# A change to a kernel

A Trainium2 kernel in raw Bass. Each change is traced through the code before it is run; then its result is given, and at the end why.

## The inputs

From the reference program:

~~~python
kernel_name = 'mk_conv_attn_hybrid_d2_conv_nhwc256_f9d7fa'
~~~

The reference program's inputs, by name, type and shape:

~~~text
x: float32 [4, 56, 56, 256]
L0_conv_Wq: float32 [256, 32]
L0_conv_bq: float32 [32]
L0_conv_Wk: float32 [256, 32]
L0_conv_bk: float32 [32]
L0_conv_Wv: float32 [256, 256]
L0_conv_bv: float32 [256]
L0_conv_rpb: float32 [8, 13, 13]
L0_conv_Wp: float32 [256, 256]
L0_conv_bp: float32 [256]
L1_attn_w_qkv: float32 [256, 768]
L1_attn_b_qkv: float32 [768]
L1_attn_w_out: float32 [256, 256]
L1_attn_b_out: float32 [256]
L1_ffn_gate_w: float32 [256, 8]
L1_ffn_gate_b: float32 [8]
L1_ffn_w1: float32 [8, 256, 1024]
L1_ffn_b1: float32 [8, 1024]
L1_ffn_w2: float32 [8, 1024, 256]
L1_ffn_b2: float32 [8, 256]
~~~

## The kernel

This version passes the check below. Parts that the changes do not touch are left out, as marked.

~~~python
from contextlib import ExitStack
import numpy as np
import concourse.bass as bass
from concourse import mybir
F32 = mybir.dt.float32
F32R = mybir.dt.float32r
U32 = mybir.dt.uint32
U8 = mybir.dt.uint8
ALU = mybir.AluOpType
ACT = mybir.ActivationFunctionType
AX_X = mybir.AxisListType.X
B, H, W, C = 4, 56, 56, 256
N = H * W
T = B * N
TT = 112
NT = N // TT
GW = 4 * TT
NG = N // GW
CC = C // 128
NH, HD, LR = 8, 32, 4
K7 = 7
RPB = 2 * K7 - 1
SUB = W // K7
HT = N // NH
ROW_BLOCKS, COL_BLOCKS = 4, 7
KEYS, CHUNK, CHUNK_FROM = 280, 98, (0, 98, 182)
KEY_ROW = (0, 11, 25, 36)
KEY_COL = (0, 5, 13, 21, 29, 37, 42)
# ... lines 29 to 34 left out
KT = (N + 127) // 128
KTAIL = N - 128 * (KT - 1)
# ... lines 37 to 40 left out
        self.eng, self.sem, self.base, self.n = eng, sem, base, 0
# ... lines 42 to 52 left out
def layer0_project(nc, A, S):
    sems = []
    with ExitStack() as ctx:
        def sb(name, shape, dt=F32):
            return ctx.enter_context(nc.sbuf_tensor("p0_" + name, shape, dt))
        def sem(name):
            sems.append(nc.alloc_semaphore("p0_" + name))
            return sems[-1]
# ... lines 61 to 64 left out
        idn = sb("idn", [TT, TT])
# ... lines 66 to 73 left out
        xT = sb("xT", [128, 2, CC, N])
        stats = sb("stats", [128, CC, NG, 6])
        mv = sb("mv", [128, CC, 2])
        gm = sb("gm", [128, CC])
        dd = sb("dd", [128, CC])
        vv = sb("vv", [128, CC])
        rstd = sb("rstd", [128, CC])
        qkh = sb("qkh", [64, N], F32R)
        qkl = sb("qkl", [64, N], F32R)
        vs = sb("vs", [98, 8, 4 * C])
        idle = sb("idle", [128, 2])
        far = sb("far", [128, 9 * KEYS])
        rp = sb("rp", [NH * RPB, RPB])
        rn = sb("rn", [NH * RPB, RPB])
        PS = ctx.enter_context(nc.psum_tensor("p0_ps", [128, 8, 512], F32))
        consts, prepared, turned, copied = sem("consts"), sem("prepared"), sem("turned"), sem("copied")
        loaded = [[sem("loaded%d%d" % (k, h)) for h in range(2)] for k in range(2)]
# ... lines 91 to 103 stand in the diff
            pool.wait_ge(filled, 2)
            for h in range(2):
                pool.wait_ge(loaded[0][h], 16)
            pool.dma_start(S["toeplitz"].rearrange("c s r w -> (c s) (r w)"), far[0:3 * SUB, 0:NH * RPB * 14])\
                .then_inc(tables_written, 16)
            for h in range(NH):
                pool.dma_start(S["bias"][h].rearrange("o p f -> p o f"),
                               far[0:TT, :].rearrange("p (o f) -> p o f", o=9)).then_inc(tables_written, 16)
            pool.wait_ge(tables_written, 16 * (NH + 1))
            for c in range(3):
                tc = COL_CASE.index(c)
                for s in range(SUB):
                    j = SUB * tc + s
                    w0 = window_start(j, W)
                    at = w0 - KEY_COL[tc]
                    pool.dma_start(S["toeplitz"][c, s, :, at:at + K7], rn[:, w0 - j + K7 - 1:w0 - j + 2 * K7 - 1])\
                        .then_inc(tables_written, 16)
            pool.wait_ge(tables_written, 16 * (NH + 1 + 3 * SUB))
            for rk in range(3):
                rb = ROW_CASE.index(rk)
                for i in range(14):
                    r = 14 * rb + i
                    w0 = window_start(r, H)
                    at, dr = 14 * (w0 - KEY_ROW[rb]), w0 - r + K7 - 1
                    for c in range(3):
                        src = S["toeplitz"][c].rearrange("s (h r) w -> h s (r w)", h=NH)[:, :, 14 * dr:14 * (dr + K7)]
                        pool.dma_start(S["bias"][:, 3 * rk + c, SUB * i:SUB * i + SUB, at:at + 14 * K7], src)\
                            .then_inc(tables_written, 16)
            pool.wait_ge(tables_written, 16 * (NH + 1 + 3 * SUB + 9 * 14))
        @block.sync
        def _(sp):
            def load(b):
                if b >= 2:
                    sp.wait_ge(turned, UNITS * (b - 1))
                for h, (j0, j1) in enumerate(HALVES):
                    sp.dma_start(xs[:, b % 2, j0:j1, :], A["x"][b, TT * j0:TT * j1, :].rearrange("(j p) c -> p j c", p=TT))\
                      .then_inc(loaded[b % 2][h], 16)
            def store_qk(b):
# ... lines 142 to 160 stand in the diff
            for dst, src in ((blk[:, :], A["group_mean"]),
                             (raw[:, :, 0:32], A["Wq0"].rearrange("(c p) n -> p c n", p=128)),
                             (raw[:, :, 32:64], A["Wk0"].rearrange("(c p) n -> p c n", p=128)),
                             (wv[:, :, :], A["Wv0"].rearrange("(c p) n -> p c n", p=128)),
                             (sqk[:, :], A["qk_scale"]),
                             (bvb[:, :], A["bv0"].rearrange("(a n) -> a n", a=1).to_broadcast([TT, C]))):
                sp.dma_start(dst, src).then_inc(consts, 16)
            for qk, src in enumerate((A["bq0"], A["bk0"])):
                for c in range(LR):
                    at = 32 * qk + SUB * c
                    sp.dma_start(bqk[at:at + SUB, :], src.rearrange("(s c a) -> c s a", c=LR, a=1)[c],
                                 allow_slow_non_contiguous=True).then_inc(consts, 16)
            load(1)
            for b in range(B):
                if b + 2 < B:
                    load(b + 2)
# ... lines 177 to 184 stand in the diff
                g, c = divmod(k, CC)
                if k == 0:
                    pe.wait_ge(loaded[b % 2][0], 16 * (b // 2 + 1))
                if k == CC * 4:
                    pe.wait_ge(loaded[b % 2][1], 16 * (b // 2 + 1))
                if b * UNITS + k >= 2:
                    pe.wait_ge(copied, b * UNITS + k - 1)
                for u in range(4):
                    last = pe.transpose(PS[:, TURN + k % 2, TT * u:TT * u + TT], xs[:, b % 2, 4 * g + u, 128 * c:128 * c + 128],
                                        idn[:, :])
                last.then_inc(turned, 1)
            def group(b, w):
                pe.wait_ge(stat, b * 2 + w + 1)
                pe.matmul(PS[:, MEAN, CC * w:CC * w + CC], blk[:, :], (mv[:, :, 0], vv[:, :])[w], start=True, stop=True)\
# ... lines 199 to 207 left out
            def value(b, j):
# ... lines 209 to 212 left out
                tok = HT * (4 * g + hh) + 98 * m
# ... lines 214 to 217 left out
            pe.wait_ge(consts, CONSTS)
# ... lines 219 to 223 left out
            for b in range(B):
                pe.wait_ge(normed, CC * (b + 1))
                for n in range(ITEMS):
# ... lines 227 to 229 left out
                        value(b, n - NG)
                    if b + 1 < B:
                        if n % 2 == 1 and n < 2 * UNITS:
                            turn(b + 1, n // 2)
                        if n == 30:
                            group(b + 1, 0)
                        if n == 32:
                            group(b + 1, 1)
        @block.scalar
        def _(act):
            def take_turned(b, k):
                g, c = divmod(k, CC)
                act.wait_ge(turned, b * UNITS + k + 1)
                act.activation(xT[:, b % 2, c, GW * g:GW * g + GW], PS[:, TURN + k % 2, 0:GW], ACT.Copy).then_inc(copied, 1)
# ... lines 244 to 250 stand in the diff
            for k in range(UNITS):
                take_turned(0, k)
            root(act, rstd[:, :], spread, rooted, 1)
            act.wait_ge(prepared, PREPARED)
            for b in range(B):
                for n in range(ITEMS):
                    if n < NG:
                        high_of(b, n)
                    if b + 1 < B:
                        if n % 2 == 1 and n < 2 * UNITS:
                            take_turned(b + 1, n // 2)
                        if n == 33:
                            root(act, rstd[:, :], spread, rooted, b + 2)
        @block.vector
        def _(dve):
# ... lines 266 to 277 left out
            def spreads(b):
                dve.wait_ge(grouped, b * 2 + 1)
                ch.after(dve.tensor_copy(gm[:, :], PS[:, MEAN, 0:CC]))
                ch.after(dve.tensor_tensor(dd[:, :], mv[:, :, 0], gm[:, :], ALU.subtract))
                ch.after(dve.tensor_tensor(dd[:, :], dd[:, :], dd[:, :], ALU.mult))
                dve.tensor_tensor(vv[:, :], dd[:, :], mv[:, :, 1], ALU.add).then_inc(stat, 1)
            def variances(b):
                dve.wait_ge(grouped, b * 2 + 2)
                dve.tensor_scalar(rstd[:, :], PS[:, MEAN, CC:2 * CC], 1e-5, None, ALU.add).then_inc(spread, 1)
            def invert(b):
                dve.wait_ge(rooted, b + 1)
                ch.after(dve.reciprocal(rstd[:, :], rstd[:, :]))
            def normalise(b, c):
                dve.tensor_scalar(xT[:, b % 2, c, :], xT[:, b % 2, c, :], gm[:, c:c + 1], rstd[:, c:c + 1],
                                  ALU.subtract, ALU.mult).then_inc(normed, 1)
# ... lines 293 to 306 stand in the diff
                                  bvb[0:98, :].rearrange("p (s d) -> p s d", d=HD), ALU.add).then_inc(v_read, 1)
            dve.memset(idle[:, :], 0.0)
            dve.memset(far[:, :], FAR).then_inc(filled, 1)
            dve.wait_ge(rpb_loaded, 16)
            dve.tensor_scalar(rn[:, :], rp[:, :], -1.0, None, ALU.mult).then_inc(filled, 1)
            for k in range(UNITS):
                collect(0, k)
            means(0)
            spreads(0)
            variances(0)
            dve.wait_ge(consts, CONSTS)
            for c in range(CC):
                for qk in range(2):
                    cols = slice(32 * qk, 32 * qk + 32)
                    dve.tensor_scalar(wqk[:, c, cols].rearrange("p (c s) -> p c s", s=SUB),
                                      raw[:, c, cols].rearrange("p (s c) -> p c s", c=LR),
                                      (-HD ** -0.5, 1.0)[qk], None, ALU.mult).then_inc(prepared, 1)
# ... lines 324 to 328 left out
            for b in range(B):
                for n in range(ITEMS):
# ... lines 331 to 334 left out
                    if b + 1 < B:
# ... lines 336 to 343 left out
                        if n == 34:
                            invert(b + 1)
                        if n in (35, 36):
                            normalise(b + 1, n - 35)
    nc.clear_and_free_semaphores(sems)
    nc.all_engine_barrier()
def layer0_attend(nc, A, S):
    sems = []
    with ExitStack() as ctx:
        def sb(name, shape, dt=F32):
            return ctx.enter_context(nc.sbuf_tensor("n0_" + name, shape, dt))
        def sem(name):
            sems.append(nc.alloc_semaphore("n0_" + name))
            return sems[-1]
# ... lines 358 to 364 stand in the diff
        idn = sb("idn", [TT, TT])
        bias = sb("bias", [TT, 4, 9, KEYS])
        qn = sb("qn", [128, SUB, HT])
        kn = sb("kn", [128, SUB, HT])
        qp = sb("qp", [128, NBLK, TT], F32R)
        kp = sb("kp", [128, H, W], F32R)
        vt = sb("vt", [CHUNK, 2, COL_BLOCKS, 3, 128])
        sm = sb("sm", [TT, 4, KEYS])
        RP = 16
        P = sb("P", [TT, RP, KEYS])
        PTs = sb("PTs", [CHUNK, 8, 3 * TT])
        mx = sb("mx", [TT, 8])
        rs = sb("rs", [TT, 8])
        rc = sb("rc", [TT, 8])
# ... lines 379 to 384 stand in the diff
        normed, turned, copied = sem("normed"), sem("turned"), sem("copied")
        mixed, out_read, stored = sem("mixed"), sem("out_read"), sem("stored")
        def since(eng, semaphore, it, each, k):
            if it * each + k > 0:
                eng.wait_ge(semaphore, it * each + k)
        def turn_bank(m):
            return PT + m % 3
        def bank_free_at(m):
            return m - 3 if m >= 3 else (U - 1, U - 3, U - 2)[m] - U
        block = ctx.enter_context(nc.Block())
        @block.sync
# ... lines 396 to 404 stand in the diff
                    at = slice(14 * KEY_ROW[rb] + CHUNK_FROM[m] + skip, 14 * KEY_ROW[rb] + CHUNK_FROM[m] + CHUNK)
                    sp.dma_start(vt[skip:CHUNK, rb % 2, :, m, :], S["vw"][b, g][:, at, :].rearrange("x p d -> p x d"))\
                      .then_inc(v_loaded[rb % 2], 16)
            def load_bias(g, rk):
                for hh in range(4):
                    sp.dma_start(bias[:, hh, 3 * rk:3 * rk + 3, :],
                                 S["bias"][4 * g + hh, 3 * rk:3 * rk + 3].rearrange("o p f -> p o f"))\
                      .then_inc(bias_loaded[rk], 16)
            def store(g, b, it, rb):
                sp.wait_ge(out_read, it * NBLK + 7 * (rb + 1))
                since(sp, stored, it, 4 * 16, 16 * rb)
                at = slice(14 * W * rb, 14 * W * (rb + 1))
                sp.dma_start(S["y0T"][b * 2 + g][:, at], yT[:, at]).then_inc(stored, 16)
            def body(it):
                g, b = divmod(it, B)
                before = divmod(it - 1, B) if it > 0 else None
                after = divmod(it + 1, B) if it < ITS - 1 else None
                for rb in range(ROW_BLOCKS):
                    since(sp, mixed, it, NBLK, 7 * rb)
                    if rb < ROW_BLOCKS - 1:
                        load_values(g, b, rb + 1)
                    elif after is not None:
                        load_values(after[0], after[1], 0)
                    if rb > 0:
                        store(g, b, it, rb - 1)
                    elif before is not None:
                        store(*before, it - 1, ROW_BLOCKS - 1)
                    if rb == 0 and after is not None:
                        sp.wait_ge(placed, it * 8 + 8)
                        load_qk(*after)
                    if it == B - 1 and rb == 1:
                        load_bias(1, 0)
                    if it == B - 1 and rb == 3:
# ... lines 438 to 448 stand in the diff
                body(it)
            store(1, B - 1, ITS - 1, ROW_BLOCKS - 1)
            sp.wait_ge(stored, ITS * ROW_BLOCKS * 16)
        @block.gpsimd
        def _(pool):
            def place(it, rb):
                r0, r1 = PIECES[rb]
                pool.tensor_copy(qp[:, COL_BLOCKS * rb:COL_BLOCKS * (rb + 1), :].rearrange("p x (i s) -> p x i s", s=SUB),
                                 qn[:, :, 98 * rb:98 * (rb + 1)].rearrange("p s (i x) -> p x i s", x=COL_BLOCKS))\
                    .then_inc(placed, 1)
                pool.tensor_copy(kp[:, r0:r1, :].rearrange("p i (x s) -> p (i x) s", s=SUB),
                                 kn[:, :, 7 * r0:7 * r1].rearrange("p s y -> p y s")).then_inc(placed, 1)
            pool.memset(kn[:, :, :], 0.0).then_inc(zeroed, 1)
            pool.wait_ge(loaded, NLOAD)
            for rb in range(ROW_BLOCKS):
                place(0, rb)
            for it in range(1, ITS):
                pool.wait_ge(loaded, (it + 1) * NLOAD)
# ... lines 467 to 470 left out
        def _(pe):
            def scores(it, n):
                rb, tc = divmod(n, COL_BLOCKS)
# ... lines 474 to 476 left out
                for hh in range(4):
                    rows = slice(32 * hh, 32 * hh + 16)
                    pe.matmul(PS[0:TT, hh, 0:KEYS].rearrange("p (r c) -> p r c", c=14), qp[rows, n, :],
                              kp[rows, KEY_ROW[rb]:KEY_ROW[rb] + 20, KEY_COL[tc]:KEY_COL[tc] + 14],
                              start=True, stop=True).then_inc(scored, 1)
            def turn(it, n):
                for hh in range(4):
                    m = 4 * n + hh
                    since(pe, copied, it, U, bank_free_at(m) + 1)
                    pe.matmul(PS[0:TT, turn_bank(m), 384:384 + TT], idn[:, :], idn[:, :], start=True, stop=True)
                    pe.wait_ge(normed, it * U + m + 1)
                    for c, k0 in enumerate(CHUNK_FROM):
                        last = pe.transpose(PS[0:CHUNK, turn_bank(m), TT * c:TT * c + TT], P[:, m % RP, k0:k0 + CHUNK],
                                            idn[:, :])
                    last.then_inc(turned, 1)
            def mix(it, n):
                rb, tc = divmod(n, COL_BLOCKS)
# ... lines 494 to 497 left out
                for c in range(3):
                    for hh in range(4):
                        last = pe.matmul(PS[32 * hh:32 * hh + 32, OUT, 0:TT], vt[:, rb % 2, tc, c, 32 * hh:32 * hh + 32],
                                         PTs[:, (4 * n + hh) % 8, TT * c:TT * c + TT], start=(c == 0), stop=(c == 2))
                last.then_inc(mixed, 1)
            def body(it, first):
                for n in range(NBLK):
                    scores(it, n)
                    if n >= 2:
                        turn(it, n - 2)
                    elif not first:
                        turn(it - 1, NBLK - 2 + n)
                    if n >= 3:
                        mix(it, n - 3)
# ... lines 512 to 518 stand in the diff
            mix(ITS - 1, NBLK - 3)
            turn(ITS - 1, NBLK - 1)
            mix(ITS - 1, NBLK - 2)
            mix(ITS - 1, NBLK - 1)
        @block.vector
        def _(dve):
            def maxima(it, n):
                rb, tc = divmod(n, COL_BLOCKS)
                case = 3 * ROW_CASE[rb] + COL_CASE[tc]
                for hh in range(4):
                    m = 4 * n + hh
                    since(dve, exped, it, U, m - 3)
                    dve.wait_ge(scored, it * U + m + 1)
                    dve.tensor_tensor_reduce(out=sm[:, hh, :], in0=PS[0:TT, hh, 0:KEYS], in1=bias[:, hh, case, :],
                                             scale=1.0, scalar=3.0e38, op0=ALU.add, op1=ALU.min,
# ... lines 534 to 542 left out
            def read_out(it, n):
                rb, tc = divmod(n, COL_BLOCKS)
# ... lines 545 to 547 left out
                dve.tensor_copy(yT[:, 14 * W * rb:14 * W * (rb + 1)].rearrange("p (i c) -> p i c", c=W)[:, :, 8 * tc:8 * tc + 8],
                                PS[:, OUT, 0:TT].rearrange("p (i s) -> p i s", s=SUB)).then_inc(out_read, 1)
            def body(it, first, fresh):
                for n in range(NBLK):
                    if fresh and n in (0, 7, 21):
                        dve.wait_ge(bias_loaded[(0, 7, 21).index(n)], (it // B + 1) * 64)
                    if n >= 4:
                        read_out(it, n - 4)
                    elif not first:
                        read_out(it - 1, NBLK - 4 + n)
                    maxima(it, n)
                    if n >= 1:
                        normalise(it, n - 1, 0)
                    elif not first:
                        normalise(it - 1, NBLK - 1, 0)
                    if n >= 1:
                        normalise(it, n - 1, 1)
# ... lines 565 to 571 stand in the diff
                normalise(ITS - 1, NBLK - 1, pair)
            for n in range(NBLK - 4, NBLK):
                read_out(ITS - 1, n)
        @block.scalar
        def _(act):
            def exponential(it, m):
                act.wait_ge(maxed, it * U + m + 1)
                since(act, turned, it, U, m - RP + 1)
                act.activation(P[:, m % RP, :], sm[:, m % 4, :], ACT.Exp, bias=mx[:, m % 8:m % 8 + 1], scale=-1.0,
                               accum_out=rs[:, m % 8:m % 8 + 1]).then_inc(exped, 1)
            def copy_turned(it, m):
                if m % 4 == 0:
                    since(act, mixed, it, NBLK, m // 4 - 1)
                act.wait_ge(turned, it * U + m + 1)
                act.activation(PTs[:, m % 8, :], PS[0:CHUNK, turn_bank(m), 0:3 * TT], ACT.Copy).then_inc(copied, 1)
# ... lines 587 to 600 left out
def layer0_output(nc, A, S):
    with ExitStack() as ctx:
        def sb(name, shape, dt=F32):
            return ctx.enter_context(nc.sbuf_tensor("o0_" + name, shape, dt))
        def sem(name):
            return ctx.enter_context(nc.semaphore("o0_" + name))
        QB = 4
        G = B * NG
        RL, RT, RS = 4, 4, 3
        idn = sb("idn", [TT, TT])
# ... lines 611 to 624 left out
        vs = sb("vs", [TT, RS, 4, C])
# ... lines 626 to 628 left out
        consts, scaled = sem("consts"), sem("scaled")
        loaded = [sem("loaded%d" % k) for k in range(RL)]
# ... lines 631 to 640 left out
        def _(sp):
            def load(k):
# ... lines 643 to 647 left out
                at = slice(GW * g, GW * g + GW)
                sp.dma_start(yT[:, k % RL, :, :], S["y0T"][2 * b:2 * b + 2, :, at].rearrange("c p n -> p c n"))\
                  .then_inc(loaded[k % RL], 16)
                sp.dma_start(ts[:, k % RT, :, :], A["x"][b, at, :].rearrange("(j p) c -> p j c", p=TT))\
                  .then_inc(loaded[k % RL], 16)
# ... lines 653 to 657 left out
            def store_qkv(k):
                b, g = divmod(k, NG)
                at = slice(GW * g, GW * g + GW)
                for q in range(QB):
                    sp.wait_ge(qk_split, QB * k + q + 1)
                    for part, src in ((0, high), (1, low)):
                        sp.dma_start(S["q1" if q < 2 else "k1"][part, b * 2 + q % 2, :, at],
                                     src[:, k % RS, q, :].bitcast(F32)).then_inc(qkv_stored[k % RS], 16)
                sp.wait_ge(v_read, 2 * k + 2)
                for g2 in range(2):
                    sp.dma_start(S["v1"][b * 2 + g2, at, :].rearrange("(j p) d -> p j d", p=TT),
                                 vs[:, k % RS, :, 128 * g2:128 * g2 + 128]).then_inc(qkv_stored[k % RS], 16)
            for dst, src in ((idn[:, :], A["eye"][0:TT, 0:TT]),
                             (wp[:, :, :], A["Wp0"].rearrange("(c p) n -> p c n", p=128)),
                             (bpb[:, :], A["bp0"].rearrange("(a n) -> a n", a=1).to_broadcast([TT, C]))):
                sp.dma_start(dst, src).then_inc(consts, 16)
            load(0)
            sp.dma_start(wqkv[:, :, :], A["w_qkv"].rearrange("(c p) n -> p c n", p=128)).then_inc(consts, 16)
            sp.dma_start(bqk[:, :], A["b_qkv"][0:2 * C].rearrange("(q p) -> p q", p=128),
                         allow_slow_non_contiguous=True).then_inc(consts, 16)
            sp.dma_start(bvb[:, :], A["b_qkv"][2 * C:3 * C].rearrange("(a n) -> a n", a=1).to_broadcast([TT, C]))\
              .then_inc(consts, 16)
# ... lines 680 to 693 left out
        def _(pool):
            pool.wait_ge(consts, 96)
# ... lines 696 to 698 left out
            for k in range(G):
                pool.wait_ge(loaded[k % RL], 32 * (k // RL + 1))
# ... lines 701 to 703 left out
        def _(pe):
            def project(k):
                pe.wait_ge(loaded[k % RL], 32 * (k // RL + 1))
# ... lines 707 to 716 left out
            def turn(k):
                pe.wait_ge(normed, 4 * k + 4)
                for c in range(CC):
                    if k >= 1:
                        pe.wait_ge(copied, CC * (k - 1) + c + 1)
                    for u in range(4):
                        last = pe.transpose(PS[:, TURN + c, TT * u:TT * u + TT], xn[:, k % 2, u, 128 * c:128 * c + 128],
                                            idn[:, :])
# ... lines 725 to 746 left out
            pe.wait_ge(consts, 96)
# ... lines 748 to 781 left out
        def _(dve):
            ch = Count(dve, chain, 0)
            def add_up(k):
                if k == 0:
                    dve.wait_ge(consts, 96)
# ... lines 787 to 821 left out
            def value(k, half):
# ... lines 823 to 826 left out
                dve.tensor_tensor(vs[:, k % RS, 2 * half:2 * half + 2, :],
# ... lines 828 to 847 left out
def layer1_attend(nc, A, S):
    with ExitStack() as ctx:
        def sb(name, shape, dt=F32):
            return ctx.enter_context(nc.sbuf_tensor("a1_" + name, shape, dt))
        def sem(name):
            return ctx.enter_context(nc.semaphore("a1_" + name))
        QUADS = 2 * B
# ... lines 855 to 857 left out
        PAIRS = KT // 2
# ... lines 859 to 865 left out
        idn = sb("idn", [128, 128])
        ones = sb("ones", [128, HD])
        qp = sb("qp", [98, 4, N], F32R)
        kp = sb("kp", [98, 4, N], F32R)
        hq = sb("hq", [96, N], F32R)
        hk = sb("hk", [96, N], F32R)
        vt = sb("vt", [128, KT, 128])
# ... lines 873 to 884 left out
        consts, cleared = sem("consts"), sem("cleared")
# ... lines 886 to 908 left out
        def shells():
            out = []
            for reach in range(NG):
                for hh in range(4):
                    for t in range(KT):
                        q_reach = (128 * t + rows_of(t) - 1) // GW
                        for k in range(NG):
                            if max(q_reach, k) == reach:
                                out.append((hh, t, k, reach))
            return out
        FIRST_MAXIMA = shells()
        def bursts():
            out, mixes, sums = [], [], []
            for n in range(2 * STEPS):
                j, t = divmod(n % STEPS, KT)
                mixes.append((n // STEPS, n % STEPS))
                if t % 2 == 1:
                    sums.append((n, (n // STEPS, j, t // 2)))
                parts = []
                if True:
                    while sums and sums[0][0] <= n - SUM_LAG:
                        parts.append(("sum",) + sums.pop(0)[1])
                    while mixes and mixes[0][0] * STEPS + mixes[0][1] < n:
                        parts.append(("mix",) + mixes.pop(0))
                out.append(parts)
# ... lines 934 to 938 left out
        for parts in opening + steady:
            for part in parts:
                if part[0] == "sum":
                    order.append(part[1:])
                elif part[2] % KT == KT - 1:
                    order.append((part[1], part[2] // KT, PAIRS))
# ... lines 945 to 959 left out
        def _(sp):
            def load_q(m, j):
                for term in range(3):
                    sp.dma_start(qp[32 * term:32 * term + 32, :, GW * j:GW * j + GW].bitcast(F32),
                                 S["q1"][(0, 0, 1)[term], m].rearrange("(h d) n -> d h n", d=HD)
                                 [:, :, GW * j:GW * j + GW]).then_inc(q_loaded[Q_PART[j]], 16)
            def load_keys(m, u):
                t0, t1 = KGROUPS[u]
                c0, c1 = 128 * t0, min(128 * t1, N)
                for term in range(3):
                    sp.dma_start(kp[32 * term:32 * term + 32, :, c0:c1].bitcast(F32),
                                 S["k1"][(0, 1, 0)[term], m].rearrange("(h d) n -> d h n", d=HD)[:, :, c0:c1])\
                      .then_inc(k_loaded[K_PART[u]], 16)
            def load_values(m, u):
                t0, t1 = KGROUPS[u]
                full = min(t1, KT - 1)
                sp.dma_start(vt[:, t0:full, :], S["v1"][m, 128 * t0:128 * full, :].rearrange("(t p) d -> p t d", p=128))                  .then_inc(v_loaded[V_PART[u]], 16)
                if t1 == KT:
                    sp.dma_start(vt[0:KTAIL, KT - 1, :], S["v1"][m, 128 * (KT - 1):N, :]).then_inc(v_loaded[V_PART[u]], 16)
            def load_head(m, hh, piece):
                head, half = slice(HD * hh, HD * hh + HD), 128 * HEAD_TILES
                for term in range(3):
                    rows = slice(32 * term, 32 * term + 32)
                    queries, keys = S["q1"][(0, 0, 1)[term], m, head, :], S["k1"][(0, 1, 0)[term], m, head, :]
                    if piece == 0:
                        sp.dma_start(hk[rows, 0:GW * (NG - 1)].bitcast(F32), keys[:, 0:GW * (NG - 1)])                          .then_inc(head_keys_loaded, 16)
                    elif piece == 1:
                        sp.dma_start(hq[rows, 0:half].bitcast(F32), queries[:, 0:half]).then_inc(head_queries_loaded, 16)
                    else:
                        sp.dma_start(hq[rows, half:N].bitcast(F32), queries[:, half:N]).then_inc(head_rest_loaded, 16)
                        sp.dma_start(hk[rows, GW * (NG - 1):N].bitcast(F32), keys[:, GW * (NG - 1):N])                          .then_inc(head_rest_loaded, 16)
# ... lines 991 to 1005 left out
            def load_neg_tail(m):
                sp.dma_start(qp[96:98, :, GW * (NG - 1):N].bitcast(F32),
                             S["neg"].rearrange("u (h t) p -> u h (t p)", h=4)[:, :, GW * (NG - 1):N])\
                  .then_inc(neg_tail_loaded, 16)
            def quad(q, first, more):
                m = q + 1
                for n in range(STEPS):
                    if not first:
# ... lines 1014 to 1023 left out
                        if n == 12:
                            sp.wait_ge(divided, q * NG)
                            sp.sem_inc(steps, 1)
                            sp.dma_start(S["y1T"][q - 1, :, GW * (NG - 1):N], yo[:, (NG - 1) % 2, :])\
# ... lines 1028 to 1055 left out
            sp.dma_start(idn[:, :], A["eye"]).then_inc(consts, 16)
# ... lines 1057 to 1072 left out
            sp.dma_start(S["y1T"][QUADS - 1, :, GW * (NG - 1):N], yo[:, (NG - 1) % 2, :])\
# ... lines 1074 to 1077 left out
        def _(pe):
# ... lines 1079 to 1100 left out
            def turn_maxima(m):
                pe.wait_ge(chain, m * CHAIN + 3)
                pe.transpose(PS[0:4 * KT, MAX + 1, 0:128], top[:, :], idn[:, :]).then_inc(top_turned, 1)
            def mix(q, n):
                j, t = divmod(n, KT)
                rows = rows_of(t)
# ... lines 1107 to 1112 left out
                if rows < 128:
                    pe.sem_inc(steps, 1)
                for hh in range(4):
                    last = pe.matmul(PS[HD * hh:HD * hh + HD, MIX, 0:GW], vt[0:rows, t, HD * hh:HD * hh + HD],
                                     P[0:rows, (2 * n + hh // 2) % (2 * RING), hh % 2, :], start=(t == 0), stop=(t == KT - 1))
                last.then_inc(mixed, 1)
                if t == KT - 1:
                    for hh in range(4):
                        last = pe.matmul(PS[HD * hh:HD * hh + HD, SUM, 0:GW], ones[0:rows, :],
                                         P[0:rows, (2 * n + hh // 2) % (2 * RING), hh % 2, :], start=False,
# ... lines 1123 to 1175 left out
            pe.wait_ge(consts, 16)
# ... lines 1177 to 1183 left out
        def _(dve):
# ... lines 1185 to 1200 left out
            def invert(q, j, part):
                cols = slice(GW // 4 * part, GW // 4 * (part + 1))
# ... lines 1203 to 1285 left out
        def _(pool):
            def quad(q):
                for j in range(NG):
                    for u in range(PAIRS):
                        for pair in range(2):
                            n = KT * j + 2 * u
                            a = 2 * (PAIRS * j + u) + pair
                            if pair == 0:
                                before, at = divmod(PAIRS * j + u - 3, PAIRS * NG)
                                since(pool, summed, q + before, SUMS * NG, SUM_NUMBER[at // PAIRS, at % PAIRS])
# ... lines 1296 to 1302 left out
def layer1_output(nc, A, S):
    with ExitStack() as ctx:
        def sb(name, shape, dt=F32):
            return ctx.enter_context(nc.sbuf_tensor("o1_" + name, shape, dt))
        def sem(name):
            return ctx.enter_context(nc.semaphore("o1_" + name))
        G = B * NG
        RL, RT = 4, 4
        idn = sb("idn", [TT, TT])
# ... lines 1312 to 1322 left out
        lg = sb("lg", [TT, B * NT, EXP])
# ... lines 1324 to 1327 left out
        consts = sem("consts")
        loaded = [sem("loaded%d" % k) for k in range(RL)]
# ... lines 1330 to 1334 left out
        zeroed, zero_stored, logits_stored = sem("zeroed"), sem("zero_stored"), sem("logits_stored")
        block = ctx.enter_context(nc.Block())
        @block.sync
        def _(sp):
            def load(k):
# ... lines 1340 to 1344 left out
                at = slice(GW * g, GW * g + GW)
                sp.dma_start(yT[:, k % RL, :, :], S["y1T"][2 * b:2 * b + 2, :, at].rearrange("c p n -> p c n"))\
                  .then_inc(loaded[k % RL], 16)
                sp.dma_start(ts[:, k % RT, :, :], S["t0"][b, at, :].rearrange("(j p) c -> p j c", p=TT))\
                  .then_inc(loaded[k % RL], 16)
# ... lines 1350 to 1355 left out
            for dst, src in ((idn[:, :], A["eye"][0:TT, 0:TT]),
# ... lines 1357 to 1360 left out
                sp.dma_start(dst, src).then_inc(consts, 16)
            for k in range(3):
                load(k)
            sp.wait_ge(zeroed, 1)
# ... lines 1365 to 1376 left out
        def _(pool):
            pool.wait_ge(consts, 80)
            for k in range(G):
                pool.wait_ge(loaded[k % RL], 32 * (k // RL + 1))
# ... lines 1381 to 1383 left out
        def _(pe):
            def project(k):
                pe.wait_ge(loaded[k % RL], 32 * (k // RL + 1))
# ... lines 1387 to 1396 left out
            def turn(k):
                pe.wait_ge(normed, 4 * k + 4)
                for c in range(CC):
                    if k >= 1:
                        pe.wait_ge(copied, CC * (k - 1) + c + 1)
                    for u in range(4):
                        last = pe.transpose(PS[:, TURN + c, TT * u:TT * u + TT], xn[:, k % 2, u, 128 * c:128 * c + 128],
                                            idn[:, :])
# ... lines 1405 to 1415 left out
            pe.wait_ge(consts, 80)
# ... lines 1417 to 1438 left out
        def _(dve):
# ... lines 1440 to 1465 left out
            dve.memset(zero[:, :], 0.0).then_inc(zeroed, 1)
            dve.memset(idle[:, :], 0.0)
            dve.wait_ge(consts, 80)
# ... lines 1469 to 1482 left out
def route(nc, A, S):
    with ExitStack() as ctx:
        def sb(name, shape, dt=F32):
            return ctx.enter_context(nc.sbuf_tensor("r_" + name, shape, dt))
        def sem(name):
            return ctx.enter_context(nc.semaphore("r_" + name))
        J = B * NT
# ... lines 1490 to 1505 left out
        before = sb("before", [TT, EXP, J])
        zeros = sb("zeros", [TT, J])
        token = sb("token", [TT, J])
        rows = sb("rows", [TT, J, 2])
        empty = sb("empty", [112, SLOTS // 112, 2])
        PS = ctx.enter_context(nc.psum_tensor("r_ps", [128, 4, 512], F32))
        loaded, chain, told, counted, shifted = sem("loaded"), sem("chain"), sem("told"), sem("counted"), sem("shifted")
# ... lines 1513 to 1520 left out
        def _(sp):
            for dst, src in ((lg[:, :, :], S["logits"]), (back[:, :], A["back"]), (first[:, :], A["first"]),
                             (upper[:, :], A["upper"]), (token[:, :], A["token"])):
                sp.dma_start(dst, src).then_inc(loaded, 16)
# ... lines 1525 to 1528 left out
        def _(pool):
# ... lines 1530 to 1533 left out
            for j in range(J):
                pool.indirect_dma_start(out=S["table"], out_offset=bass.IndirectOffsetOnAxis(ap=slotu[:, j:j + 1], axis=0),
                                        in_=rows[:, j, :], in_offset=None, bounds_check=SLOTS - 1,
# ... lines 1537 to 1550 left out
        def _(dve):
# ... lines 1552 to 1554 left out
            dve.wait_ge(loaded, 80)
# ... lines 1556 to 1589 left out
            ch.after(dve.reciprocal(rows[:, :, 1], prob[:, :]))
            dve.tensor_copy(rows[:, :, 0], token[:, :]).then_inc(placed, 1)
def experts(nc, A, S):
    with ExitStack() as ctx:
        def sb(name, shape, dt=F32):
            return ctx.enter_context(nc.sbuf_tensor("e_" + name, shape, dt))
        def sem(name):
            return ctx.enter_context(nc.semaphore("e_" + name))
        FB = FF // 128
# ... lines 1599 to 1604 left out
        idn = sb("idn", [128, 128])
# ... lines 1606 to 1634 left out
        consts, cleared, told, high_made = sem("consts"), sem("cleared"), sem("told"), sem("high_made")
        gathered = [sem("gathered%d" % g) for g in range(SG)]
        loaded = [sem("loaded0"), sem("loaded1")]
# ... lines 1638 to 1652 left out
        def first_weights(k):
            if k < CC:
                return w1[:, k, :], w1h[:, 0, k, :], w1l[:, 0, k, :]
            at = slice(FB // 2 * (k - CC), FB // 2 * (k - CC) + FB // 2)
            return w2[:, at, :], w2h[:, 0, at, :], w2l[:, 0, at, :]
# ... lines 1658 to 1664 left out
        def _(sp):
            def load(e, p):
                sp.dma_start(tab[:, p, 0:ST - 1, :],
                             S["table"][bass.ds(e * CAP, 128 * (ST - 1)), :].rearrange("(t p) b -> p t b", p=128))\
                  .then_inc(loaded[p], 16)
                sp.dma_start(tab[0:STAIL, p, ST - 1, :], S["table"][bass.ds(e * CAP + 128 * (ST - 1), STAIL), :])\
                  .then_inc(loaded[p], 16)
                sp.dma_start(b1[:, p, :], A["b1"][e].rearrange("(c p) -> p c", p=128),
                             allow_slow_non_contiguous=True).then_inc(loaded[p], 16)
                sp.dma_start(b2b[:, p, :], A["b2"][bass.ds(e, 1), :].to_broadcast([128, C])).then_inc(loaded[p], 16)
# ... lines 1675 to 1678 left out
            sp.dma_start(idn[:, :], A["eye"]).then_inc(consts, 16)
# ... lines 1680 to 1700 left out
        def _(pool):
# ... lines 1702 to 1708 left out
            def split_weights(e, p, u):
# ... lines 1710 to 1712 left out
                if u < 8:
                    c, at = u // 4, slice(256 * (u % 4), 256 * (u % 4) + 256)
                    raw, high, low = w1[:, c, at], w1h[:, p, c, at], w1l[:, p, c, at]
# ... lines 1716 to 1743 left out
        def _(pe):
            def turn(e, g):
                tiles = range(4 * g, min(4 * g + 4, ST))
                pe.wait_ge(normed, e * ST + tiles[-1] + 1)
                for c in range(CC):
# ... lines 1749 to 1751 left out
                    for t in tiles:
                        last = pe.transpose(PS[:, c, 128 * (t % 4):128 * (t % 4) + size(t)],
                                            xn[0:size(t), t % 4, 128 * c:128 * c + 128],
                                            idn[0:size(t), 0:size(t)])
                    last.then_inc(turned, 1)
            def expert(i, p, more):
                e = 2 * i + p
                pe.wait_ge(weights_split, (e + 1) * ST)
                for g in range(SG):
                    tiles = range(4 * g, min(4 * g + 4, ST))
                    pe.wait_ge(low_made, e * (CC * SG) + (g + 1) * CC)
                    for f in range(FB):
                        n = g * FB + f
                        pe.wait_ge(plain_made, e * (SG * FB) + n + 1)
                        at = slice(128 * f, 128 * f + 128)
                        terms = [(a[:, p, c, at], b[:, g % 2, c, 0:width(g)])
# ... lines 1768 to 1775 left out
                    for t in tiles:
                        pe.wait_ge(scaled, e * ST + t + 1)
                        at = slice(128 * (t % 4), 128 * (t % 4) + size(t))
                        for f in range(FB):
                            if t == tiles[0]:
                                pe.wait_ge(split_made, e * (SG * FB) + g * FB + f + 1 + RH)
                            for k, (a, b) in enumerate(((hTh, w2h), (hTh, w2l), (hTl, w2h))):
                                last = pe.matmul(PS[0:size(t), 5 + t % 2, 0:C], a[:, f, at], b[:, p, f, :],
# ... lines 1784 to 1786 left out
            pe.wait_ge(consts, 16)
# ... lines 1788 to 1790 left out
        def _(act):
# ... lines 1792 to 1797 left out
            def expert(i, p, more):
                e = 2 * i + p
                act.wait_ge(loaded[p], (i + 1) * 64)
# ... lines 1801 to 1829 left out
        def _(dve):
# ... lines 1831 to 1836 left out
            def tell(i, p):
                dve.wait_ge(loaded[p], (i + 1) * 64)
# ... lines 1839 to 1913 left out
                            finish(t - 1)
                    finish(tiles[-1])
                assert ch.n == CHAIN - (0 if more else 2 * LN_CHAIN), ch.n
            tell(0, 0)
            for k in range(CC + 2):
                raw, high, low = first_weights(k)
                dve.wait_ge(high_made, ST // (CC + 2) * (k + 1))
                dve.tensor_tensor(low, raw, high.bitcast(F32), ALU.subtract).then_inc(weights_split, ST // (CC + 2))
            first = Count(dve, chain, 0)
            normalise(first, 0, 0, 0)
            low_of_turned(0, 0)
            normalise(first, 0, 0, 1)
            for_experts(dve, expert)
STAGES = (layer0_project, layer0_attend, layer0_output, layer1_attend, layer1_output, route, experts)
# ... lines 1928 to 1935 stand in the diff
    "q1": [2, 2 * B, 128, N],
    "k1": [2, 2 * B, 128, N],
    "v1": [2 * B, N, 128],
    "neg": [2, 4 * KT, 128],
    "y1T": [2 * B, 128, N],
    "t1": [T + 1, C],
    "logits": [TT, B * NT, EXP],
    "table": [SLOTS, 2],
}
INPUTS = {
    "x": "x", "L0_conv_Wq": "Wq0", "L0_conv_bq": "bq0", "L0_conv_Wk": "Wk0", "L0_conv_bk": "bk0",
    "L0_conv_Wv": "Wv0", "L0_conv_bv": "bv0", "L0_conv_rpb": "rpb", "L0_conv_Wp": "Wp0", "L0_conv_bp": "bp0",
    "L1_attn_w_qkv": "w_qkv", "L1_attn_b_qkv": "b_qkv", "L1_attn_w_out": "w_out", "L1_attn_b_out": "b_out",
    "L1_ffn_gate_w": "gate_w", "L1_ffn_gate_b": "gate_b", "L1_ffn_w1": "w1", "L1_ffn_b1": "b1",
    "L1_ffn_w2": "w2", "L1_ffn_b2": "b2",
}
def shape_constants():
    one = np.ones((128, 1), np.float32)
    group = C // 32
    return {
        "eye": np.eye(128, dtype=np.float32),
        "group_mean": np.kron(np.eye(128 // group, dtype=np.float32), np.full((group, group), 1.0 / group, np.float32)),
# ... lines 1958 to 1961 left out
        "token": np.arange(T, dtype=np.float32).reshape(B * NT, TT).T.copy(),
    }
def build(nc, A, S):
    A = dict(A)
# ... lines 1966 to 1970 left out
def kernel(**inputs):
# ... lines 1972 to 1974 left out
    arrays, A = {}, {}
# ... lines 1976 to 1978 left out
        A[short] = nc.dram_tensor("in_" + short, a.shape, mybir.dt.from_np(a.dtype), kind="ExternalInput").ap()
    A["out"] = nc.dram_tensor("result", (B, H, W, C), F32, kind="ExternalOutput").ap()
    S = {n: nc.dram_tensor("scratch_" + n, s, F32, kind="Internal").ap() for n, s in SCRATCH.items()}
# ... lines 1982 to 1984 left out
~~~

## The check

Each version is built for the chip and then run in the instruction-level simulator with its race detector on. The run must end, and the outputs must be finite and agree with the reference within bounds. A version can fail by a data race, a semaphore race, a deadlock, NaN or inf, wrong values, a read of memory that it has not written, or a refusal by the build. The simulator fills memory that was never written with NaN and refuses most reads of bytes that still belong to an earlier tile.

## Change 1, to the kernel above

~~~diff
--- before.py
+++ after.py
@@ -91,13 +91,20 @@
         stat, grouped, normed, chain = sem("stat"), sem("grouped"), sem("normed"), sem("chain")
         qk_made, qk_high, qk_split = sem("qk_made"), sem("qk_high"), sem("qk_split")
         v_made, v_read = sem("v_made"), sem("v_read")
-        qk_stored, v_stored, relaid = sem("qk_stored"), sem("v_stored"), sem("relaid")
+        qk_stored, v_stored = sem("qk_stored"), [sem("v_stored%d" % g) for g in range(2)]
         spread, rooted = sem("spread"), sem("rooted")
         rpb_loaded, filled, tables_written = sem("rpb_loaded"), sem("filled"), sem("tables_written")
         CONSTS = 16 * 15
         PREPARED = 2 * CC + 1
         CHAIN = 7
         HALVES = ((0, 16), (16, NT))
+        STRIP_PARTS = []
+        for tc in range(COL_BLOCKS):
+            for xb in range(COL_BLOCKS):
+                c0, c1 = max(KEY_COL[tc], SUB * xb), min(KEY_COL[tc] + 14, SUB * xb + SUB)
+                if c0 < c1:
+                    STRIP_PARTS.append((tc, xb, c0 - SUB * xb, c1 - SUB * xb, c0 - KEY_COL[tc]))
+        V_STORES = 16 * len(STRIP_PARTS)
         block = ctx.enter_context(nc.Block())
         @block.gpsimd
         def _(pool):
@@ -142,19 +149,16 @@
                 sp.wait_ge(qk_split, NG * (b + 1))
                 for qk in range(2):
                     rows = slice(32 * qk, 32 * qk + 32)
-                    for term in range(4):
-                        src = (qkh, qkl)[(term // 2, (0, 1, 1, 0)[term])[qk]]
+                    for term in range(2 + qk):
+                        src = (qkh, qkl)[term % 2]
                         sp.dma_start(S["qk0"][b, qk, :, term].rearrange("h c s t -> (c s) h t"),
                                      src[rows, :].rearrange("p (h t) -> p h t", h=NH).bitcast(F32)).then_inc(qk_stored, 16)
             def store_values(b, g):
                 sp.wait_ge(v_read, b * VT + 16 * (g + 1))
-                sp.dma_start(S["v0"][b, g].rearrange("(m t s) d -> t m (s d)", m=4, s=SUB), vs[:, 4 * g:4 * g + 4, :])\
-                  .then_inc(v_stored, 16)
-                sp.wait_ge(v_stored, 16 * (2 * b + g + 1))
-                for tc in range(COL_BLOCKS):
-                    sp.dma_start(S["vw"][b, g, tc].rearrange("(r c) d -> r c d", c=14),
-                                 S["v0"][b, g].rearrange("(r c) d -> r c d", c=W)[:, KEY_COL[tc]:KEY_COL[tc] + 14, :])\
-                      .then_inc(relaid, 16)
+                for tc, xb, s0, s1, at in STRIP_PARTS:
+                    sp.dma_start(S["vw"][b, g, tc].rearrange("(m r c) d -> r m (c d)", m=4, c=14)
+                                 [:, :, 128 * at:128 * (at + s1 - s0)],
+                                 vs[xb:98:COL_BLOCKS, 4 * g:4 * g + 4, 128 * s0:128 * s1]).then_inc(v_stored[g], 16)
             sp.dma_start(rp[:, :], A["rpb"].rearrange("h a b -> (h a) b")).then_inc(rpb_loaded, 16)
             sp.dma_start(idn[:, :], A["eye"][0:TT, 0:TT]).then_inc(consts, 16)
             load(0)
@@ -177,8 +181,9 @@
                 store_qk(b)
                 for g in range(2):
                     store_values(b, g)
-            sp.wait_ge(relaid, 16 * (B * 2 * COL_BLOCKS))
-            sp.wait_ge(qk_stored, 16 * (B * 8))
+            for g in range(2):
+                sp.wait_ge(v_stored[g], V_STORES * B)
+            sp.wait_ge(qk_stored, 16 * (B * 5))
         @block.tensor
         def _(pe):
             def turn(b, k):
@@ -244,7 +249,7 @@
             def high_of(b, g):
                 n = NG * b + g
                 if g == 0 and b > 0:
-                    act.wait_ge(qk_stored, 16 * 8 * b)
+                    act.wait_ge(qk_stored, 16 * 5 * b)
                 act.wait_ge(qk_made, n + 1)
                 act.activation(qkh[:, GW * g:GW * g + GW], PS[0:64, QK + n % 2, 0:GW], ACT.Identity, bias=bqk[:, 0:1])\
                    .then_inc(qk_high, 1)
@@ -293,14 +298,14 @@
             def low_of(b, g):
                 n = NG * b + g
                 if g == 0 and b > 0:
-                    dve.wait_ge(qk_stored, 16 * 8 * b)
+                    dve.wait_ge(qk_stored, 16 * 5 * b)
                 dve.wait_ge(qk_high, n + 1)
                 dve.scalar_tensor_tensor(qkl[:, GW * g:GW * g + GW], PS[0:64, QK + n % 2, 0:GW], bqk[:, 0:1],
                                          qkh[:, GW * g:GW * g + GW].bitcast(F32), ALU.add, ALU.subtract).then_inc(qk_split, 1)
             def value(b, j):
                 n = VT * b + j
                 if j % 16 == 0 and b > 0:
-                    dve.wait_ge(v_stored, 16 * (2 * (b - 1) + j // 16 + 1))
+                    dve.wait_ge(v_stored[j // 16], V_STORES * b)
                 dve.wait_ge(v_made, n + 1)
                 dve.tensor_tensor(vs[:, j // 4, :].rearrange("p (s h d) -> p s h d", s=SUB, h=4)[:, :, j % 4, :],
                                   PS[0:98, VAL + n % 3, 0:C].rearrange("p (s d) -> p s d", d=HD),
@@ -358,7 +363,7 @@
         NBLK = ROW_BLOCKS * COL_BLOCKS
         U = 4 * NBLK
         ITS = 2 * B
-        NLOAD = 16 * 8
+        NLOAD = 16 * 16
         NV = 16 * 3
         PIECES = ((0, 11), (11, 25), (25, 36), (36, 56))
         PT, OUT = 4, 7
@@ -379,6 +384,7 @@
         yT = sb("yT", [128, N])
         PS = ctx.enter_context(nc.psum_tensor("n0_ps", [128, 8, 512], F32))
         consts, zeroed, loaded, placed = sem("consts"), sem("zeroed"), sem("loaded"), sem("placed")
+        padded = sem("padded")
         bias_loaded = [sem("bias_loaded%d" % k) for k in range(3)]
         v_loaded = [sem("v_loaded0"), sem("v_loaded1")]
         scored, maxed, exped, inverted = sem("scored"), sem("maxed"), sem("exped"), sem("inverted")
@@ -396,9 +402,12 @@
         def _(sp):
             def load_qk(g, b):
                 for hh in range(4):
-                    rows = slice(32 * hh, 32 * hh + 16)
-                    sp.dma_start(qn[rows, :, :], S["qk0"][b, 0, 4 * g + hh].rearrange("e c s t -> (e c) s t")).then_inc(loaded, 16)
-                    sp.dma_start(kn[rows, :, :], S["qk0"][b, 1, 4 * g + hh].rearrange("e c s t -> (e c) s t")).then_inc(loaded, 16)
+                    for half in range(2):
+                        rows = slice(32 * hh + 8 * half, 32 * hh + 8 * half + 8)
+                        sp.dma_start(qn[rows, :, :], S["qk0"][b, 0, 4 * g + hh, 0:2].rearrange("e c s t -> (e c) s t"))\
+                          .then_inc(loaded, 16)
+                        sp.dma_start(kn[rows, :, :], S["qk0"][b, 1, 4 * g + hh, half:half + 2].rearrange("e c s t -> (e c) s t"))\
+                          .then_inc(loaded, 16)
             def load_values(g, b, rb):
                 for m in range(3):
                     skip = 14 if m == 2 else 0
@@ -438,11 +447,12 @@
                         load_bias(1, 1)
                     if it == B and rb == 0:
                         load_bias(1, 2)
+            sp.dma_start(idn[:, :], A["eye"][0:TT, 0:TT]).then_inc(consts, 16)
+            sp.wait_ge(zeroed, 2)
+            load_qk(0, 0)
+            load_bias(0, 0)
+            sp.wait_ge(padded, 1)
             load_values(0, 0, 0)
-            load_bias(0, 0)
-            sp.dma_start(idn[:, :], A["eye"][0:TT, 0:TT]).then_inc(consts, 16)
-            sp.wait_ge(zeroed, 3)
-            load_qk(0, 0)
             load_bias(0, 1)
             load_bias(0, 2)
             for it in range(ITS):
@@ -512,7 +522,7 @@
                     elif not first:
                         mix(it - 1, NBLK - 3 + n)
             pe.wait_ge(consts, 16)
-            pe.wait_ge(zeroed, 3)
+            pe.wait_ge(zeroed, 2)
             for it in range(ITS):
                 body(it, it == 0)
             turn(ITS - 1, NBLK - 2)
@@ -565,7 +575,7 @@
                     elif not first:
                         normalise(it - 1, NBLK - 1, 1)
             dve.memset(qn[:, :, :], 0.0).then_inc(zeroed, 1)
-            dve.memset(vt[0:14, :, :, 2, :], 0.0).then_inc(zeroed, 1)
+            dve.memset(vt[0:14, :, :, 2, :], 0.0).then_inc(padded, 1)
             for it in range(ITS):
                 body(it, it == 0, it % B == 0)
             for pair in range(2):
@@ -1928,8 +1938,7 @@
 SCRATCH = {
     "toeplitz": [3, SUB, NH * RPB, 14],
     "bias": [NH, 9, TT, KEYS],
-    "qk0": [B, 2, NH, 4, LR, SUB, HT],
-    "v0": [B, 2, N, 128],
+    "qk0": [B, 2, NH, 3, LR, SUB, HT],
     "vw": [B, 2, COL_BLOCKS, H * 14, 128],
     "y0T": [2 * B, 128, N],
     "t0": [B, N, C],
~~~

### Trace

1. Diff in order.
- Project semaphores: `relaid` is gone and `v_stored` becomes a list of two. `STRIP_PARTS` and `V_STORES` are new.
- `store_qk`: 2 + 3 DMAs per batch in place of 8. `qk0` keeps three terms.
- `store_values`: writes `vw` straight from `vs`. `v0` and its wait go.
- Final waits, and the waits in `high_of`, `low_of` and `value`, take the new counts.
- Attend: `NLOAD` becomes 256, `padded` is new, and `load_qk` loads 8-row halves.
- Attend start-up order changes. `zeroed` waits drop from 3 to 2, and the `vt` memset raises `padded`.
- `SCRATCH`: `qk0` shrinks and `v0` is dropped.

2. Strip table. SUB = 56//7 = 8 and KEY_COL = 0, 5, 13, 21, 29, 37, 42. For tc=0, columns 0..14 give xb 0 (0-8, at 0) and xb 1 (8-14, at 8). For tc=1, 5..19 gives xb 0 (s 5-8, at 0), xb 1 (0-8, at 3) and xb 2 (0-3, at 11). For tc=3, 21..35 gives xb 2 (5-8, at 0), xb 3 (0-8, at 3) and xb 4 (0-3, at 11). For tc=6, 42..56 gives xb 5 (2-8, at 0) and xb 6 (0-8, at 6). The lengths add to 14 each time. Parts: 2+3+3+3+3+3+2 = 19, so `V_STORES` is 304.

3. Does the direct store put each token where the two-step copy did? The removed line laid tokens out as `(m t s)` with t on partitions, m=4, t=98, s=8, so token = 784m + 8t + s. One m is 14 image rows of 56, so t = 7r + xb and column = 8·xb + s. `vs[xb:98:COL_BLOCKS, ...]` takes partitions xb, xb+7, ..., xb+91, which is r = 0..13, 14 partitions for xb=0 and also for xb=6 (6..97). The destination `"(m r c) d -> r m (c d)"` has r = 784/(4·14) = 14, and image row 14m + r. Columns `128*at` onward hold key column `at`, matching `c0 - KEY_COL[tc]`. Both sides have shape [14, 4, 128·(s1−s0)]. The placement is identical, and `vw` is fully covered with no element written twice.

4. Is the source legal for a DMA? Partitions are reached by dim 0 alone, with a step of seven rows; later dims stay inside one partition (m steps 1024 elements, then a contiguous run up to 1024). The DMA page of the Trainium skill warns against later dims that step partitions, which does not occur here. The one-row-step rule on the SBUF page is stated for compute engines' operands. No printed rule forbids the stride on a DMA.

5. Can `vs` be overwritten while a strip store still reads it? `value(b, j)` at j=0 and j=16 waits `v_stored[j // 16], V_STORES * b`. For b=1, j=0 that is 304 = 19·16, all stores of g=0 in batch 0. For b=3 it is 912, all three earlier batches. Stores of batch b for g are issued only after `v_read` reaches 32b + 16(g+1), which itself follows that wait, so a later batch cannot fill the count early. Slots 4g..4g+3 match j//4 for the half. Stores completing out of order inside a batch do no harm, since only the total is awaited.

6. The removed wait between `v0` and `vw` guarded a DRAM read-back that no longer exists. The closing waits, `V_STORES * B` = 1216 on each of two semaphores, cover every `vw` write before the stage ends. No printed line other than the deleted ones names `v0` or `relaid`.

7. Could the DVE and SP lock up? DVE at batch b waits for stores of b−1, which SP issues after `store_qk(b-1)`, needing `qk_split` = 7b, and `v_read` of b−1. Both come from work on earlier batches. SP's `load(b + 2)` waits as before. No cycle arises from the new waits.

8. `store_qk`. Terms are `(qkh, qkl)[term % 2]`: q stores h, l; k stores h, l, h. DMA count per batch is 2+3 = 5, agreeing with `16 * 5 * b` (80, 160, 240) and the final 320. Each batch's stores wait `qk_split` NG·(b+1), which follows the waits in `high_of` and `low_of`, so the counter cannot mix batches.

9. Is q term 2, never written, ever read? `load_qk` reads q at `0:2` in both halves, and k at `half:half + 2`, that is 0:2 and 1:3. Only k has a term 2, and it is written. That question is settled by the slices.

10. Do the score terms still pair up? The old 16 rows were q h,h,l,l against k h,l,l,h: products hh, hl, ll, lh. The new rows are q h,l,h,l against k h,l,l,h: hh, ll, hl, lh. The same four products enter the contraction in `qp[rows, n, :]` and `kp[rows, ...]`; only addition order changes. Rows 32hh+8·half to +8 equal two terms × LR 4, so shapes agree.

11. `NLOAD`: 4 heads × 2 halves × 2 tensors = 16 DMAs, 256 per iteration. The pool waits `(it + 1) * NLOAD`, and the next load follows `placed` at it·8+8, after the pool's eighth copy. Counts match, and iterations stay apart.

12. Zeroing. `zeroed` is raised by `pool.memset(kn...)` and `dve.memset(qn...)`: 2 in all, so a wait for 2 needs both. SP issues `load_qk` after it. Does PE lose its order against the `vt` memset, now on `padded`? `mix` reads all 98 rows of chunk 2. SP waits `padded` before `load_values(0, 0, 0)`, hence before any `v_loaded` increment. PE's waits in `mix` sit in left-out lines, but the loaded rows of `vt` can be read only behind the DMA semaphore raised after `padded`. The order therefore carries through to the memset, which covers both buffers.

13. Start-up progress: `idn` goes first, SP waits on memsets that head the pool and DVE programs, then loads queries and bias, then waits on the second DVE memset. DVE reaches `body` with nothing it needs withheld. `bias_loaded` and `v_loaded` keep their counts.

14. Names: the outer `tc`, `xb`, `c0`, `c1` loops do not disturb the pool body, which assigns its own `tc`. SBUF is unchanged in these stages, and one semaphore is added.

15. No fault follows from the printed lines. The riskiest new access is the strided read of `vs` by the strip stores; the partition identity t = 7r + xb and the wait `dve.wait_ge(v_stored[j // 16], V_STORES * b)` close it. The remaining doubt is the builder's handling of a partition step of 7. A pass is forecast.

Verdict before the run: it passes the check (chance of passing: 88 in 100).

### Result

The version passed the check. It also gave the right result on a Trainium2 chip.

## Why change 1 passed

A near version failed with a semaphore race:

~~~text
SemaphoreRace: DVE (I-1593) waits for semaphore $118 p0_v_stored >= 304, which can be met by SP (I-249) (incremented it to 16), SP (I-250) (incremented it to 32), SP (I-251) (incremented it to 48), SP (I-252) (incremented it to 64), SP (I-253) (incremented it to 80), SP (I-254) (incremented it to 96), SP (I-255) (incremented it to 112), SP (I-256) (incremented it to 128), SP (I-257) (incremented it to 144), SP (I-258) (incremented it to 160), SP (I-259) (incremented it to 176), SP (I-260) (incremented it to 192), SP (I-261) (incremented it to 208), SP (I-262) (incremented it to 224), SP (I-263) (incremented it to 240), SP (I-264) (incremented it to 256), SP (I-265) (incremented it to 272), S [cut]
~~~

From that version to this one:

~~~diff
--- before.py
+++ after.py
@@ -92,5 +92,5 @@
         qk_made, qk_high, qk_split = sem("qk_made"), sem("qk_high"), sem("qk_split")
         v_made, v_read = sem("v_made"), sem("v_read")
-        qk_stored, v_stored = sem("qk_stored"), sem("v_stored")
+        qk_stored, v_stored = sem("qk_stored"), [sem("v_stored%d" % g) for g in range(2)]
         spread, rooted = sem("spread"), sem("rooted")
         rpb_loaded, filled, tables_written = sem("rpb_loaded"), sem("filled"), sem("tables_written")
@@ -159,5 +159,5 @@
                     sp.dma_start(S["vw"][b, g, tc].rearrange("(m r c) d -> r m (c d)", m=4, c=14)
                                  [:, :, 128 * at:128 * (at + s1 - s0)],
-                                 vs[xb:98:COL_BLOCKS, 4 * g:4 * g + 4, 128 * s0:128 * s1]).then_inc(v_stored, 16)
+                                 vs[xb:98:COL_BLOCKS, 4 * g:4 * g + 4, 128 * s0:128 * s1]).then_inc(v_stored[g], 16)
             sp.dma_start(rp[:, :], A["rpb"].rearrange("h a b -> (h a) b")).then_inc(rpb_loaded, 16)
             sp.dma_start(idn[:, :], A["eye"][0:TT, 0:TT]).then_inc(consts, 16)
@@ -182,5 +182,6 @@
                 for g in range(2):
                     store_values(b, g)
-            sp.wait_ge(v_stored, V_STORES * (B * 2))
+            for g in range(2):
+                sp.wait_ge(v_stored[g], V_STORES * B)
             sp.wait_ge(qk_stored, 16 * (B * 5))
         @block.tensor
@@ -305,5 +306,5 @@
                 n = VT * b + j
                 if j % 16 == 0 and b > 0:
-                    dve.wait_ge(v_stored, V_STORES * (2 * (b - 1) + j // 16 + 1))
+                    dve.wait_ge(v_stored[j // 16], V_STORES * b)
                 dve.wait_ge(v_made, n + 1)
                 dve.tensor_tensor(vs[:, j // 4, :].rearrange("p (s h d) -> p s h d", s=SUB, h=4)[:, :, j % 4, :],
~~~

The weakest place is the reuse of `vs`. `value(b, j)` may overwrite a half of `vs` only when all strip stores of that half have finished reading it, and each half now has 19 stores (304 = 19·16) that may finish in any order.

What keeps it right is `.then_inc(v_stored[g], 16)` with `dve.wait_ge(v_stored[j // 16], V_STORES * b)`. At b=1, j=0 only the 19 stores of g=0 in batch 0 can have raised the awaited semaphore. Batch 1's g=0 stores come only after `v_read`, which DVE raises after that wait.

The near version shared one `v_stored` and waited `V_STORES * (2 * (b - 1) + j // 16 + 1)`, again 304 at b=1, j=0. SP issues the g=1 stores behind `v_read` alone, so 38 stores may be in flight; 18 of g=0 and one of g=1 also reach 304. That is the reported wait of `p0_v_stored >= 304`. The list is cut at 272, so that g=1 stores stand in it is likely, not printed.

The original kernel shared one semaphore safely because `sp.wait_ge(v_stored, 16 * (2 * b + g + 1))` let each store finish before the next. The rule comes from the message, and the Trainium skill's DMA page agrees: DMAs in flight that share a semaphore can fill each other's count.

The trace in hindsight. The forecast was right. Step 5 decided it: per-half counts of 304 and 912, with later batches held behind `v_read`. Step 6 is incomplete: the deleted wait also kept a shared count exact by serialising the stores, a second role now taken by the split semaphore. Step 5's 32 per batch rests on `VT`, whose line is left out, though eight slots of four values fit it. Step 12 presumes PE's waits in `mix`, also left out. The run settles the doubts in steps 4 and 15: the builder accepts a DMA source with a partition step of 7, and the chip gave the right result.

To carry over. When one store becomes several DMAs and a wait between groups is removed, list every increment that can be in flight at each remaining threshold; groups awaited separately need separate semaphores, or an order that puts the later group's increments after the earlier group's increments or after the wait that counts them.
